# Per-item conditional mixing, then a top-four mixture-of-experts feed-forward with residual

A Trainium2 kernel in raw Bass, and a series of changes to it. Each change is traced through the code, then its result is given.

The kernel gathers one mixing matrix per item, multiplies it into `x` on the tensor engine, and keeps the result as a high and a low float32r part. The vector engine turns the router logits into four experts, weights and sorted slots per token, and the Pool engine scatters the token rows to `sent` in slot order while the shared expert runs. `rounds` then drives 24 pairs of 128-row items through a software pipeline on the sync, tensor, scalar and vector engines, with a ring of four slots in `xt` and `yo`. Pool scatters the weighted results to `result`, and these are read back, summed four per token and added to `acc`, which already holds `x` and the shared expert. Ordering between engines is by explicit semaphores; most routing steps of the vector engine are counted on `route`.

## The kernel

This version passes the check below.

~~~python
from contextlib import ExitStack
import numpy as np
import concourse.bass as bass
from concourse import mybir
ALU = mybir.AluOpType
ACT = mybir.ActivationFunctionType
AX = mybir.AxisListType
F32 = mybir.dt.float32
BF16 = mybir.dt.bfloat16
F32R = mybir.dt.float32r
I32 = mybir.dt.int32
U32 = mybir.dt.uint32
P = 128
TOP_K = 4
def adaln_ffn(nc, x, itok, cond_w, w_router, we1, we3, we2, ws1, ws3, ws2, out):
    B, C, D = x.shape
    E, _, H = we1.shape
    HS = ws1.shape[1]
    T = B * C
    KD = D // P
    TT = T // P
    Q = P // C
    HALF = T // 2
    TH = HALF // P
    NSH = HS // H
    UNITS = NSH + E
    WC = 2 * KD * H + D
    RAW = 4
    LEAD = 2
    STAY_WARM = 7
    ROUNDED = [1, 1, 1, 2, 2, 2, 2, 3]
    AMID = [0, 1, 1, 1, 1, 1, 1, 1]
    BEHIND = [0, 0, 0, 1, 1, 1, 1, 0]
    LAST = 3
    POOL_E = 2
    WARM = 8
    TILES = T * TOP_K // P
    ITEMS = TILES + E - 1
    PAIRS = (ITEMS + 1) // 2
    ITEMS_UP = 2 * PAIRS
    XW = D + 2
    RESULTS = T * TOP_K
    KEY = 2 * RESULTS
    RING = 4
    LAG = 2
    assert POOL_E + sum(ROUNDED) == E and POOL_E + sum(AMID) + sum(BEHIND) + LAST == E
    assert NSH == RAW and E % RAW == 0 and H == P and D == 2 * H and HALF == 512 and TH == 4
    with ExitStack() as ctx:
        def sb(name, shape, dt=F32):
            return ctx.enter_context(nc.sbuf_tensor(name, shape, dt))
        def sem(name):
            return ctx.enter_context(nc.semaphore(name))
        sent = nc.dram_tensor("sent", [RESULTS, XW], F32).ap()
        result = nc.dram_tensor("result", [RESULTS, D], F32).ap()
        acc = sb("acc", [P, TT, D])
        itok_all = sb("itok_all", [P, B], I32)
        chan = sb("chan", [P, Q])
        chan_i = sb("chan_i", [P, Q], I32)
        gather_idx = sb("gather_idx", [P, TT], I32)
        cond_g = sb("cond_g", [P, TT, C])
        cond_bd = sb("cond_bd", [P, TT, P])
        y_hi = sb("y_hi", [P, KD, T], F32R)
        y_lo = sb("y_lo", [P, KD, T], F32R)
        rows = sb("rows", [P, 2 * TT * XW])
        y_row = rows[:, :].rearrange("p (c t w) -> p c t w", c=2, w=XW)
        where_i = sb("where_i", [P, TT, TOP_K], I32)
        where = sb("where", [P, TT, TOP_K])
        key = sb("key", [P, TT, TOP_K])
        wr = sb("wr", [P, KD, E])
        wr_pair = sb("wr_pair", [P, KD, 2, E], F32R)
        lgt = sb("lgt", [2 * E, T])
        ident = sb("ident", [P, P])
        w_raw = sb("w_raw", [P, RAW, WC])
        w_hi = sb("w_hi", [P, E, WC], F32R)
        w_lo = sb("w_lo", [P, E, WC], F32R)
        back_in = w_lo[:, :, :].rearrange("p e n -> p (e n)")[:, 0:TT * TOP_K * D].bitcast(F32).rearrange("p (t k d) -> p t k d", t=TT, k=TOP_K)
        sil = sb("sil", [P, 2, HALF])
        g = sb("g", [P, 2, HALF])
        g_hi = sb("g_hi", [P, 2, HALF], F32R)
        g_lo = sb("g_lo", [P, 2, HALF], F32R)
        xt = sb("xt", [P, RING, 2, XW])
        yo = sb("yo", [P, RING, 2, D])
        warm = yo[:, 0, :, :].rearrange("p i d -> p (i d)")
        dest_i = sb("dest_i", [P, PAIRS, 2], I32)
        lg = sb("lg", [P, TT, E])
        lmax = sb("lmax", [P, TT])
        prob = sb("prob", [P, TT, E])
        psumv = sb("psumv", [P, TT])
        prec = sb("prec", [P, TT])
        top_v = sb("top_v", [P, TT, 8])
        top_i = sb("top_i", [P, TT, 8], U32)
        top_f = sb("top_f", [P, TT, TOP_K])
        top_w = sb("top_w", [P, TT, TOP_K])
        top_s = sb("top_s", [P, TT])
        top_r = sb("top_r", [P, TT])
        iota_i = sb("iota_i", [P, E], I32)
        iota_e = sb("iota_e", [P, E])
        pick = sb("pick", [P, TT, TOP_K, E])
        picked = sb("picked", [P, TT, TOP_K, E])
        mask = sb("mask", [P, TT, E], BF16)
        tri = sb("tri", [P, P], BF16)
        ones = sb("ones", [P, P], BF16)
        tri_e = sb("tri_e", [P, E, E])
        count = sb("count", [P, E])
        before_e = sb("before_e", [P, E, E])
        base_e = sb("base_e", [P, E])
        end_e = sb("end_e", [P, E])
        span_i = sb("span_i", [P, 2, E], I32)
        span = sb("span", [P, 2, E])
        spanned = sb("spanned", [P, E])
        base_i = sb("base_i", [P, E])
        end_i = sb("end_i", [P, E])
        ahead = sb("ahead", [P, E])
        stride = sb("stride", [P, E])
        slot_te = sb("slot_te", [P, TT, E])
        slot_i = sb("slot_i", [P, TT, TOP_K], I32)
        item_i = sb("item_i", [P, ITEMS_UP], I32)
        item = sb("item", [P, ITEMS_UP])
        ended = sb("ended", [P, ITEMS_UP, E])
        item_e = sb("item_e", [P, ITEMS_UP])
        item_key = sb("item_key", [P, PAIRS, 2], I32)
        item_t = sb("item_t", [P, ITEMS_UP])
        row_w = sb("row_w", [P, RING, 2])
        item_e_i = sb("item_e_i", [1, PAIRS + 1, 4], I32)
        item_t_i = sb("item_t_i", [1, ITEMS_UP], I32)
        gate_ps = [ctx.enter_context(nc.psum_tensor(f"gate_ps{h}", [P, HALF], F32)) for h in range(2)]
        up_ps = [ctx.enter_context(nc.psum_tensor(f"up_ps{h}", [P, HALF], F32)) for h in range(2)]
        down_ps = [[ctx.enter_context(nc.psum_tensor(f"down_ps{h}{j}", [P, HALF], F32)) for j in range(2)]
                   for h in range(2)]
        y_ps = [[gate_ps[h], up_ps[h]] for h in range(2)]
        lgt_ps = [down_ps[1][j][0:2 * E, :] for j in range(2)]
        lg_ps = down_ps[1][1]
        rank_ps = down_ps[1][1]
        row_ps = [down_ps[0][0], down_ps[0][1], gate_ps[1], up_ps[1]]
        xt_ps, gu_ps, out_ps = ([b[:, :].rearrange("p (i d) -> p i d", i=2) for b in banks] for banks in (gate_ps, up_ps, down_ps[1]))
        gt_ps = [b[:, 0:2 * P].rearrange("p (i d) -> p i d", i=2) for b in down_ps[0]]
        tx = [y[:, :, 0:HALF].rearrange("p b (i d) -> p b i d", i=2) for y in (y_hi, y_lo)]
        tg = [v[:, :, 0:2 * P].rearrange("p b (i d) -> p b i d", i=2) for v in (g_hi, g_lo)]
        t_sil, t_gated = (v[:, :, 0:2 * P].rearrange("p b (i d) -> p b i d", i=2) for v in (sil, g))
        x_in = [sem(f"x_in{h}") for h in range(2)]
        itok_in = sem("itok_in")
        wr_in = sem("wr_in")
        iota_done = sem("iota_done")
        const_done = sem("const_done")
        idx_done = sem("idx_done")
        gathered = [sem(f"gathered{h}") for h in range(2)]
        zeroed = sem("zeroed")
        bd_done = sem("bd_done")
        warm_ready = sem("warm_ready")
        cond_done = sem("cond_done")
        y_hi_done = sem("y_hi_done")
        y_lo_done = sem("y_lo_done")
        wr_hi_done = sem("wr_hi_done")
        wr_lo_done = sem("wr_lo_done")
        lgt_done = sem("lgt_done")
        lgt_out = sem("lgt_out")
        lg_done = sem("lg_done")
        row_done = sem("row_done")
        row_out = sem("row_out")
        key_done = sem("key_done")
        route = sem("route")
        exp_in = sem("exp_in")
        exp_done = sem("exp_done")
        mask_done = sem("mask_done")
        rank_done = sem("rank_done")
        slot_done = sem("slot_done")
        items_done = sem("items_done")
        token_sent = [sem(f"token_sent{k}") for k in range(TOP_K)]
        w_in = [sem(f"w_in{k}") for k in range(RAW)]
        lead_hi = sem("lead_hi")
        lead_split = sem("lead_split")
        pool_hi = sem("pool_hi")
        pool_split = sem("pool_split")
        late_hi = sem("late_hi")
        late_split = sem("late_split")
        gate_done = sem("gate_done")
        up_done = sem("up_done")
        silu_done = sem("silu_done")
        g_done = sem("g_done")
        g_hi_done = sem("g_hi_done")
        g_lo_done = sem("g_lo_done")
        down_done = sem("down_done")
        added = sem("added")
        xt_in = [sem(f"xt_in{r}") for r in range(RING)]
        t_turned = sem("t_turned")
        t_x_hi = sem("t_x_hi")
        t_x_lo = sem("t_x_lo")
        t_dest = sem("t_dest")
        t_weight = sem("t_weight")
        t_gate_up = sem("t_gate_up")
        t_silu = sem("t_silu")
        t_g = sem("t_g")
        t_g_turned = sem("t_g_turned")
        t_g_hi = sem("t_g_hi")
        t_g_lo = sem("t_g_lo")
        t_down = sem("t_down")
        t_out = sem("t_out")
        result_out = [sem(f"result_out{r}") for r in range(RING)]
        back = [sem(f"back{t}") for t in range(TT)]
        combined = sem("combined")
        out_done = sem("out_done")
        x_tiles = x.rearrange("(g q) c t -> (q c) g t", q=Q)
        out_tiles = out.rearrange("(g q) c t -> (q c) g t", q=Q)
        cond_rows = cond_w.rearrange("s c d -> (s c) d")
        def w_slot(u):
            return E - NSH + u
        def w13(w, slot, m, k):
            at = (k * 2 + m) * H
            return w[:, slot, at:at + H]
        def w2(w, slot):
            return w[:, slot, 2 * KD * H:WC]
        def of(w, e, a, b):
            return w[:, bass.ds(e, 1), a:b].rearrange("p a n -> p (a n)")
        def spread(v, n):
            return v.rearrange("p (a b) -> p a b", b=1).to_broadcast((v.shape[0], v.shape[1], n))
        def repeat(v, n):
            return v.rearrange("p (b a) -> p b a", b=1).to_broadcast((v.shape[0], n, v.shape[1]))
        START = LAG + RING
        LOOPS = (PAIRS - START) // RING
        def rounds(eng, body):
            def at(q, r):
                def pair(d):
                    a, b = (q, r - d) if r >= d else (q - 1, r - d + RING)
                    if isinstance(q, int) and not 0 <= RING * a + b < PAIRS:
                        return None
                    return a, b
                body(pair)
            for i in range(START):
                at(i // RING, i % RING)
            with eng.Fori(0, LOOPS) as m:
                for u in range(RING):
                    at(m + (START + u) // RING, (START + u) % RING)
            for i in range(START + LOOPS * RING, PAIRS + LAG):
                at(i // RING, i % RING)
        def number(pair):
            return RING * pair[0] + pair[1]
        def halves(n):
            return 1 if ITEMS % 2 and isinstance(n, int) and n == PAIRS - 1 else 2
        def reused(pair):
            return not isinstance(pair[0], int) or pair[0] > 0
        block = ctx.enter_context(nc.Block())
        @block.sync
        def _(sp):
            sp.dma_start(itok_all[:, :], itok.rearrange("(a b) -> a b", a=1).to_broadcast((P, B))).then_inc(itok_in, 16)
            for h in range(2):
                sp.dma_start(acc[:, TH * h:TH * h + TH, :], x_tiles[:, TH * h:TH * h + TH, :]).then_inc(x_in[h], 16)
            def load(k, s1, s3, s2):
                for m, s in enumerate((s1, s3)):
                    dst = w_raw[:, k, 0:2 * KD * H].rearrange("p (k m h) -> p k m h", k=KD, m=2)[:, :, m, :]
                    sp.dma_start(dst, s).then_inc(w_in[k], 16)
                sp.dma_start(w2(w_raw, k), s2).then_inc(w_in[k], 16)
            def load_expert(k, e):
                s1, s3 = (w.rearrange("e (k p) h -> e p k h", p=P)[bass.ds(e, 1)]
                          .rearrange("e p k h -> (e p) k h") for w in (we1, we3))
                load(k, s1, s3, we2[bass.ds(e, 1)].rearrange("e h d -> (e h) d"))
            for k in range(NSH):
                s1, s3 = (w.rearrange("(k p) (s h) -> s p k h", p=P, h=H)[k] for w in (ws1, ws3))
                load(k, s1, s3, ws2[k * H:(k + 1) * H, :])
            for k in range(RAW):
                if k < LEAD:
                    sp.wait_ge(lead_split, k + 1)
                else:
                    sp.wait_ge(pool_split, k - LEAD + 1)
                load_expert(k, k)
            for k in range(POOL_E):
                sp.wait_ge(pool_split, NSH - LEAD + k + 1)
                load_expert(k, RAW + k)
            for k in range(POOL_E, RAW):
                sp.wait_ge(late_split, k - POOL_E + 1)
                load_expert(k, RAW + k)
            with sp.Fori(2, E // RAW) as i:
                for k in range(RAW):
                    sp.wait_ge(late_split, (i - 1) * RAW + k - POOL_E + 1)
                    load_expert(k, i * RAW + k)
            for k in range(TOP_K):
                sp.wait_ge(token_sent[k], 16 * TT)
            sp.wait_ge(items_done, 5)
            loads = []
            def load_tiles(n):
                registers = [sp.alloc_register(f"tile{len(loads)}_{i}") for i in range(2)]
                loads.append(n)
                sp.load(registers, item_t_i[0:1, bass.ds(2 * n, 2)])
                return [sp.snap(r, donate=True, min_val=0, max_val=TILES - 1) for r in registers]
            def load_pair(pair):
                t = pair(0)
                if t is None:
                    return
                tiles = load_tiles(number(t))
                if reused(t):
                    sp.wait_ge(t_dest, number(t) - RING + 1)
                for i in range(2):
                    src = sent.rearrange("(t p) w -> t p w", p=P)[bass.ds(tiles[i], 1)].rearrange("t p w -> (t p) w")
                    sp.dma_start(xt[:, t[1], i, :], src).then_inc(xt_in[t[1]], 16)
            rounds(sp, load_pair)
            for r in range(RING):
                sp.wait_ge(result_out[r], 16 * sum(halves(n) for n in range(r, PAIRS, RING)))
            for t in range(TT):
                src = result.rearrange("(t p k) d -> t p (k d)", p=P, k=TOP_K)[t]
                sp.dma_start(back_in[:, t, :, :].rearrange("p k d -> p (k d)"), src).then_inc(back[t], 16)
        @block.gpsimd
        def _(pool):
            pool.iota(chan_i[:, :], pattern=[[-C, Q]], base=0, channel_multiplier=1).then_inc(iota_done, 1)
            pool.iota(iota_i[:, :], pattern=[[1, E]], base=0, channel_multiplier=0).then_inc(const_done, 1)
            pool.iota(item_i[:, :], pattern=[[1, ITEMS_UP]], base=0, channel_multiplier=0).then_inc(const_done, 1)
            pool.iota(where_i[:, :, :], pattern=[[TOP_K * P, TT], [1, TOP_K]], base=0, channel_multiplier=TOP_K).then_inc(const_done, 1)
            pool.memset(ident[:, :], 1.0).then_inc(const_done, 1)
            pool.memset(tri[:, :], 1.0).then_inc(const_done, 1)
            pool.memset(tri_e[:, :, :], 1.0).then_inc(const_done, 1)
            pool.memset(ones[:, :], 1.0).then_inc(const_done, 1)
            pool.wait_ge(const_done, 7)
            pool.affine_select(out=ident[:, :], in_=ident[:, :], compare_op=ALU.is_equal, fill=0.0, base=0,
                               pattern=[[-1, P]], channel_multiplier=1).then_inc(const_done, 1)
            pool.affine_select(out=tri[:, :], in_=tri[:, :], compare_op=ALU.is_gt, fill=0.0, base=0,
                               pattern=[[1, P]], channel_multiplier=-1).then_inc(const_done, 1)
            pool.affine_select(out=tri_e[:, :, :], in_=tri_e[:, :, :], compare_op=ALU.is_gt, fill=0.0, base=0,
                               pattern=[[1, E], [-1, E]], channel_multiplier=0).then_inc(const_done, 1)
            pool.wait_ge(idx_done, Q)
            for t in range(TT):
                pool.indirect_dma_start(
                    cond_g[:, t, :], None, cond_rows,
                    bass.IndirectOffsetOnAxis(ap=gather_idx[:, t:t + 1], axis=0),
                ).then_inc(gathered[t // TH], 16)
            pool.wait_ge(zeroed, 2)
            zeros = xt[:, :, :, :].rearrange("p r i w -> p (r i w)")[:, 0:WC]
            for n in range(NSH - LEAD + POOL_E):
                k, use, slot = (n + LEAD, 1, w_slot(n + LEAD)) if n < NSH - LEAD else (n + LEAD - NSH, 2, n + LEAD - NSH)
                pool.wait_ge(w_in[k], 48 * use)
                pool.tensor_tensor(w_hi[:, slot, :], w_raw[:, k, :], zeros, ALU.add).then_inc(pool_hi, 1)
                pool.wait_ge(pool_hi, n + 1)
                pool.tensor_tensor(w_lo[:, slot, :], w_raw[:, k, :], w_hi[:, slot, :].bitcast(F32), ALU.subtract).then_inc(pool_split, 1)
            pool.wait_ge(key_done, 2)
            pool.wait_ge(row_out, 8)
            pool.wait_ge(slot_done, 1)
            for k in range(TOP_K):
                if k >= 2:
                    pool.wait_ge(token_sent[k - 2], 16 * TT)
                    pool.tensor_copy(y_row[:, k % 2, :, D].bitcast(I32), key[:, :, k]).then_inc(key_done, 1)
                    pool.tensor_copy(y_row[:, k % 2, :, D + 1], top_w[:, :, k]).then_inc(key_done, 1)
                    pool.wait_ge(key_done, 2 * k)
                for t in range(TT):
                    pool.indirect_dma_start(
                        sent, bass.IndirectOffsetOnAxis(ap=slot_i[:, t, k:k + 1], axis=0),
                        y_row[:, k % 2, t, :], None,
                    ).then_inc(token_sent[k], 16)
            for n in range(PAIRS):
                r = n % RING
                pool.wait_ge(t_dest, n + 1)
                pool.wait_ge(t_out, n + 1)
                for i in range(halves(n)):
                    pool.indirect_dma_start(
                        result, bass.IndirectOffsetOnAxis(ap=dest_i[:, n, i:i + 1], axis=0),
                        yo[:, r, i, :], None, bounds_check=RESULTS - 1, oob_is_err=False,
                    ).then_inc(result_out[r], 16)
        @block.scalar
        def _(act):
            act.dma_start(wr[:, :, :], w_router.rearrange("(k p) e -> p k e", p=P)).then_inc(wr_in, 16)
            act.wait_ge(wr_in, 16)
            act.activation(wr_pair[:, :, 0, :], wr[:, :, :], ACT.Copy).then_inc(wr_hi_done, 1)
            def lead(k):
                act.wait_ge(w_in[k], 48)
                act.activation(w_hi[:, w_slot(k), :], w_raw[:, k, :], ACT.Copy).then_inc(lead_hi, 1)
            lead(0)
            lead(1)
            for h in range(2):
                for k in range(KD):
                    act.wait_ge(cond_done, KD * h + k + 1)
                    act.activation(y_hi[:, k, h * HALF:(h + 1) * HALF], y_ps[h][k][:, :], ACT.Copy).then_inc(y_hi_done, 1)
            for h in range(2):
                act.wait_ge(lgt_done, h + 1)
                act.activation(lgt[:, h * HALF:(h + 1) * HALF], lgt_ps[h], ACT.Copy).then_inc(lgt_out, 1)
            def copy_rows(j):
                act.wait_ge(row_done, j + 1)
                for c in range(2):
                    act.activation(y_row[:, c, 2 * j:2 * j + 2, 0:D], row_ps[j][:, :].rearrange("p (i d) -> p i d", i=2), ACT.Copy).then_inc(row_out, 1)
            copy_rows(0)
            act.wait_ge(exp_in, 1)
            act.activation(prob[:, :, :], lg[:, :, :], ACT.Exp).then_inc(exp_done, 1)
            for j in range(1, 4):
                copy_rows(j)
            def late(e):
                act.wait_ge(w_in[e % RAW], 48 * (e // RAW + 2))
                if e >= w_slot(0):
                    act.wait_ge(down_done, 2 * (e - w_slot(0) + 1))
                act.activation(w_hi[:, e, :], w_raw[:, e % RAW, :], ACT.Copy).then_inc(late_hi, 1)
            for s in range(2 * NSH):
                h = s % 2
                act.wait_ge(gate_done, s + 1)
                if s >= 2:
                    act.wait_ge(g_done, s - 1)
                act.activation(sil[:, h, :], gate_ps[h][:, :], ACT.Silu).then_inc(silu_done, 1)
                act.wait_ge(g_done, s + 1)
                if s >= 2:
                    act.wait_ge(down_done, s - 1)
                act.activation(g_hi[:, h, :], g[:, h, :], ACT.Copy).then_inc(g_hi_done, 1)
                first = POOL_E + sum(ROUNDED[:s])
                for e in range(first, first + ROUNDED[s]):
                    late(e)
            def pair_round(pair):
                if t := pair(2):
                    n, b, m = number(t), t[1] % 2, halves(number(t))
                    act.wait_ge(t_g_turned, n + 1)
                    act.activation(tg[0][:, b, 0:m, :], gt_ps[b][:, 0:m, :], ACT.Copy).then_inc(t_g_hi, 1)
                if t := pair(0):
                    n, b, m = number(t), t[1] % 2, halves(number(t))
                    act.wait_ge(t_turned, n + 1)
                    act.activation(tx[0][:, b, 0:m, :], xt_ps[b][:, 0:m, :], ACT.Copy).then_inc(t_x_hi, 1)
                if t := pair(1):
                    n, b, m = number(t), t[1] % 2, halves(number(t))
                    act.wait_ge(t_gate_up, n + 1)
                    act.activation(t_sil[:, b, 0:m, :], gu_ps[b][:, 0:m, 0:H], ACT.Silu).then_inc(t_silu, 1)
                if t := pair(2):
                    n, m = number(t), halves(number(t))
                    if reused(t):
                        act.wait_ge(result_out[t[1]], 32 * t[0])
                    act.wait_ge(t_down, n + 1)
                    act.wait_ge(t_weight, n + 1)
                    for i in range(m):
                        ins = act.activation(yo[:, t[1], i, :], out_ps[t[1] % 2][:, i, :], ACT.Copy, scale=row_w[:, t[1], i:i + 1])
                    ins.then_inc(t_out, 1)
            act.wait_ge(late_split, E - POOL_E)
            rounds(act, pair_round)
            for t in range(TT):
                act.wait_ge(combined, 3 * t + 3)
                act.dma_start(out_tiles[:, t, :], acc[:, t, :]).then_inc(out_done, 16)
            act.wait_ge(out_done, 16 * TT)
        @block.vector
        def _(dve):
            dve.memset(warm, 0.0).then_inc(warm_ready, 1)
            dve.wait_ge(iota_done, 1)
            dve.tensor_copy(chan[:, :], chan_i[:, :]).then_inc(route, 1)
            dve.wait_ge(route, 1)
            dve.wait_ge(itok_in, 16)
            for q in range(Q):
                r = slice(q * C, (q + 1) * C)
                dve.tensor_scalar(gather_idx[r, :], itok_all[r, q::Q], float(C), chan[r, q:q + 1], ALU.mult, ALU.add).then_inc(idx_done, 1)
            dve.memset(cond_bd[:, :, :], 0.0).then_inc(zeroed, 1)
            dve.memset(xt[:, :, :, :], 0.0).then_inc(zeroed, 1)
            dve.memset(item_e_i[:, :, :], 0).then_inc(zeroed, 1)
            dve.wait_ge(wr_hi_done, 1)
            dve.tensor_tensor(wr_pair[:, :, 1, :], wr[:, :, :], wr_pair[:, :, 0, :].bitcast(F32), ALU.subtract).then_inc(wr_lo_done, 1)
            dve.wait_ge(zeroed, 3)
            def block_diagonal(h):
                dve.wait_ge(gathered[h], 16 * TH)
                for q in range(Q):
                    r = slice(q * C, (q + 1) * C)
                    t = slice(TH * h, TH * h + TH)
                    dve.tensor_copy(cond_bd[r, t, r], cond_g[r, t, :]).then_inc(bd_done, 1)
            def rest_of_lead(k):
                dve.wait_ge(lead_hi, k + 1)
                dve.tensor_tensor(w_lo[:, w_slot(k), :], w_raw[:, k, :], w_hi[:, w_slot(k), :].bitcast(F32), ALU.subtract).then_inc(lead_split, 1)
            rest_of_lead(0)
            block_diagonal(0)
            rest_of_lead(1)
            block_diagonal(1)
            for h in range(2):
                for k in range(KD):
                    dve.wait_ge(y_hi_done, KD * h + k + 1)
                    r = slice(h * HALF, (h + 1) * HALF)
                    dve.tensor_tensor(y_lo[:, k, r], y_ps[h][k][:, :], y_hi[:, k, r].bitcast(F32), ALU.subtract).then_inc(y_lo_done, 1)
            def gated(s):
                h = s % 2
                dve.wait_ge(silu_done, s + 1)
                dve.wait_ge(up_done, s + 1)
                if s >= 2:
                    dve.wait_ge(g_hi_done, s - 1)
                    dve.wait_ge(g_lo_done, s - 1)
                dve.tensor_tensor(g[:, h, :], sil[:, h, :], up_ps[h][:, :], ALU.mult).then_inc(g_done, 1)
            done = [1]
            def step(ins):
                done[0] += 1
                ins.then_inc(route, 1)
            def chain(ins):
                step(ins)
                dve.wait_ge(route, done[0])
            dve.wait_ge(const_done, 10)
            step(dve.tensor_copy(iota_e[:, :], iota_i[:, :]))
            step(dve.tensor_copy(where[:, :, :], where_i[:, :, :]))
            step(dve.tensor_copy(item[:, :], item_i[:, :]))
            dve.wait_ge(lg_done, 1)
            lg_v = lg_ps[:, 0:TT * 2 * E].rearrange("p (t m e) -> p t m e", e=E, m=2)
            chain(dve.tensor_reduce(lg[:, :, :], lg_v.rearrange("p t m e -> p t e m"), AX.X, ALU.add))
            chain(dve.tensor_reduce(lmax[:, :], lg[:, :, :], AX.X, ALU.max))
            dve.tensor_tensor(lg[:, :, :], lg[:, :, :], spread(lmax[:, :], E), ALU.subtract).then_inc(exp_in, 1)
            dve.wait_ge(exp_done, 1)
            chain(dve.tensor_reduce(psumv[:, :], prob[:, :, :], AX.X, ALU.add))
            chain(dve.reciprocal(prec[:, :], psumv[:, :]))
            chain(dve.tensor_tensor(prob[:, :, :], prob[:, :, :], spread(prec[:, :], E), ALU.mult))
            for t in range(TT):
                step(dve.max(top_v[:, t, :], prob[:, t, :]))
            dve.wait_ge(route, done[0])
            for t in range(TT):
                step(dve.max_index(top_i[:, t, :], top_v[:, t, :], prob[:, t, :]))
            dve.wait_ge(route, done[0])
            chain(dve.tensor_copy(top_f[:, :, :], top_i[:, :, 0:TOP_K]))
            chain(dve.tensor_tensor(pick[:, :, :, :].rearrange("p t k e -> p (t k) e"), repeat(iota_e[:, :], TT * TOP_K),
                                    spread(top_f[:, :, :].rearrange("p t k -> p (t k)"), E), ALU.is_equal))
            with nc.allow_low_precision(reason="0 and 1 are exact in bfloat16"):
                dve.tensor_reduce(mask[:, :, :], pick[:, :, :, :].rearrange("p t k e -> p t e k"), AX.X, ALU.add).then_inc(mask_done, 1)
            chain(dve.scalar_tensor_tensor(out=key[:, :, :], in0=top_f[:, :, :], scalar=float(KEY), in1=where[:, :, :], op0=ALU.mult, op1=ALU.add))
            dve.tensor_copy(y_row[:, :, :, D].bitcast(I32), key[:, :, 0:2].rearrange("p t k -> p k t")).then_inc(key_done, 1)
            chain(dve.tensor_reduce(top_s[:, :], top_v[:, :, 0:TOP_K], AX.X, ALU.add))
            chain(dve.reciprocal(top_r[:, :], top_s[:, :]))
            chain(dve.tensor_scalar(top_r[:, :], top_r[:, :], TOP_K / (TOP_K + 1.0), None, ALU.mult))
            chain(dve.tensor_tensor(top_w[:, :, :], top_v[:, :, 0:TOP_K], spread(top_r[:, :], TOP_K), ALU.mult))
            dve.tensor_copy(y_row[:, :, :, D + 1], top_w[:, :, 0:2].rearrange("p t k -> p k t")).then_inc(key_done, 1)
            dve.wait_ge(rank_done, 1)
            rank_v = rank_ps[:, 0:(TT + 1) * E].rearrange("p (t e) -> p t e", e=E)
            def before(out, v):
                chain(dve.tensor_tensor(before_e[:, :, :], tri_e[:, :, :], repeat(v, E), ALU.mult))
                chain(dve.tensor_reduce(out, before_e[:, :, :], AX.X, ALU.add))
            chain(dve.tensor_copy(count[:, :], rank_v[:, TT, :]))
            before(base_e[:, :], count[:, :])
            chain(dve.tensor_tensor(slot_te[:, :, :], repeat(base_e[:, :], TT), rank_v[:, 0:TT, :], ALU.add))
            chain(dve.tensor_tensor(picked[:, :, :, :], pick[:, :, :, :],
                                    slot_te[:, :, :].rearrange("p t (a e) -> p t a e", a=1).to_broadcast((P, TT, TOP_K, E)), ALU.mult))
            with nc.allow_low_precision(reason="whole numbers"):
                dve.tensor_reduce(slot_i[:, :, :], picked[:, :, :, :], AX.X, ALU.add).then_inc(slot_done, 1)
            def spans():
                chain(dve.tensor_tensor(end_e[:, :], base_e[:, :], count[:, :], ALU.add))
                step(dve.tensor_copy(span_i[:, 0, :], base_e[:, :]))
                chain(dve.tensor_scalar(span_i[:, 1, :], end_e[:, :], float(P - 1), None, ALU.add))
                chain(dve.tensor_scalar(span_i[:, :, :], span_i[:, :, :], P.bit_length() - 1, None, ALU.logical_shift_right))
                chain(dve.tensor_copy(span[:, :, :], span_i[:, :, :]))
                chain(dve.tensor_tensor(spanned[:, :], span[:, 1, :], span[:, 0, :], ALU.subtract))
                chain(dve.scalar_tensor_tensor(out=count[:, :], in0=count[:, :], scalar=1.0, in1=spanned[:, :], op0=ALU.min, op1=ALU.mult))
                before(base_i[:, :], count[:, :])
                step(dve.tensor_tensor(end_i[:, :], base_i[:, :], count[:, :], ALU.add))
                step(dve.memset(stride[:, :], 0.0))
                chain(dve.tensor_tensor(ahead[:, :], span[:, 0, :], base_i[:, :], ALU.subtract))
                chain(dve.tensor_tensor(stride[:, 0:E - 1], ahead[:, 1:E], ahead[:, 0:E - 1], ALU.subtract))
            def experts_of_items():
                chain(dve.tensor_tensor(ended[:, :, :], repeat(end_i[:, :], ITEMS_UP), spread(item[:, :], E), ALU.is_le))
                chain(dve.tensor_reduce(item_e[:, :], ended[:, :, :], AX.X, ALU.add))
                pair_e = item_e[0:1, :].rearrange("p (n i) -> p n i", i=2)
                dve.tensor_scalar(item_e_i[:, 0:PAIRS, 0:2], pair_e, float(E - 1), None, ALU.min).then_inc(items_done, 1)
                dve.tensor_scalar(item_e_i[:, 1:PAIRS + 1, 2:4], pair_e, float(E - 1), None, ALU.min).then_inc(items_done, 1)
                dve.tensor_scalar(item_key[:, :, :], item_e[:, :].rearrange("p (n i) -> p n i", i=2), float(KEY), None, ALU.mult).then_inc(items_done, 1)
            def tiles_of_items():
                chain(dve.tensor_tensor(ended[:, :, :], ended[:, :, :], repeat(stride[:, :], ITEMS_UP), ALU.mult))
                chain(dve.tensor_reduce(item_t[:, :], ended[:, :, :], AX.X, ALU.add))
                dve.tensor_tensor(item_t[:, :], item_t[:, :], item[:, :], ALU.add).then_inc(items_done, 1)
                dve.wait_ge(items_done, 4)
                dve.tensor_scalar(item_t_i[:, :], item_t[0:1, :], float(TILES - 1), None, ALU.min).then_inc(items_done, 1)
            gated(0)
            def late(e):
                dve.wait_ge(late_hi, e - POOL_E + 1)
                dve.tensor_tensor(w_lo[:, e, :], w_raw[:, e % RAW, :], w_hi[:, e, :].bitcast(F32), ALU.subtract).then_inc(late_split, 1)
            for s in range(2 * NSH):
                h = s % 2
                if s:
                    gated(s)
                first = POOL_E + sum(AMID[:s]) + sum(BEHIND[:s])
                for e in range(first, first + AMID[s]):
                    late(e)
                dve.wait_ge(g_hi_done, s + 1)
                if s >= 2:
                    dve.wait_ge(down_done, s - 1)
                dve.tensor_tensor(g_lo[:, h, :], g[:, h, :], g_hi[:, h, :].bitcast(F32), ALU.subtract).then_inc(g_lo_done, 1)
                if s == 1:
                    spans()
                elif s == 2:
                    experts_of_items()
                elif s == 3:
                    tiles_of_items()
                for e in range(first + AMID[s], first + AMID[s] + BEHIND[s]):
                    late(e)
            late(E - 3)
            for h in range(2):
                dve.wait_ge(down_done, 2 * NSH - 1 + h)
                for j in range(2):
                    t = TH * h + 2 * j
                    dve.scalar_tensor_tensor(out=acc[:, t:t + 2, :], in0=down_ps[h][j][:, :].rearrange("p (i d) -> p i d", i=2),
                                             scalar=1.0 / (TOP_K + 1), in1=acc[:, t:t + 2, :], op0=ALU.mult, op1=ALU.add).then_inc(added, 1)
                late(E - 2 + h)
            def pair_round(pair):
                if t := pair(2):
                    n, b, m = number(t), t[1] % 2, halves(number(t))
                    dve.wait_ge(t_g_hi, n + 1)
                    dve.tensor_tensor(tg[1][:, b, 0:m, :], gt_ps[b][:, 0:m, :], tg[0][:, b, 0:m, :].bitcast(F32), ALU.subtract).then_inc(t_g_lo, 1)
                if t := pair(0):
                    n, r, b, m = number(t), t[1], t[1] % 2, halves(number(t))
                    dve.wait_ge(t_x_hi, n + 1)
                    dve.tensor_tensor(tx[1][:, b, 0:m, :], xt_ps[b][:, 0:m, :], tx[0][:, b, 0:m, :].bitcast(F32), ALU.subtract).then_inc(t_x_lo, 1)
                    dve.tensor_copy(row_w[:, r, 0:m], xt[:, r, 0:m, D + 1]).then_inc(t_weight, 1)
                    dest = dest_i[:, bass.ds(n, 1), 0:m].rearrange("p a i -> p (a i)")
                    keys = xt[:, r, 0:m, D].bitcast(I32)
                    dve.tensor_tensor(dest, keys, item_key[:, bass.ds(n, 1), 0:m].rearrange("p a i -> p (a i)"), ALU.bitwise_xor).then_inc(t_dest, 1)
                if t := pair(1):
                    n, b, m = number(t), t[1] % 2, halves(number(t))
                    dve.wait_ge(t_silu, n + 1)
                    dve.tensor_tensor(t_gated[:, b, 0:m, :], t_sil[:, b, 0:m, :], gu_ps[b][:, 0:m, H:2 * H], ALU.mult).then_inc(t_g, 1)
            rounds(dve, pair_round)
            for t in range(TT):
                half = yo[:, t % RING, :, :]
                dve.wait_ge(back[t], 16)
                dve.tensor_tensor(half, back_in[:, t, 0:2, :], back_in[:, t, 2:4, :], ALU.add).then_inc(combined, 1)
                dve.wait_ge(combined, 3 * t + 1)
                dve.tensor_tensor(half[:, 0, :], half[:, 0, :], half[:, 1, :], ALU.add).then_inc(combined, 1)
                dve.wait_ge(combined, 3 * t + 2)
                dve.tensor_tensor(acc[:, t, :], acc[:, t, :], half[:, 0, :], ALU.add).then_inc(combined, 1)
        @block.tensor
        def _(pe):
            pe.wait_ge(warm_ready, 1)
            for i in range(WARM):
                pe.matmul(row_ps[0][:, :], warm[:, 0:P], warm, start=True, stop=True)
            for h in range(2):
                pe.wait_ge(x_in[h], 16)
                pe.wait_ge(bd_done, Q * (h + 1))
                for k in range(KD):
                    for t in range(TH * h, TH * h + TH):
                        c = (t % TH) * P
                        last = pe.matmul(y_ps[h][k][:, c:c + P], acc[:, t, k * P:(k + 1) * P], cond_bd[:, t, :],
                                         start=True, stop=True)
                    last.then_inc(cond_done, 1)
            pe.wait_ge(wr_hi_done, 1)
            pe.wait_ge(wr_lo_done, 1)
            for h in range(2):
                n = 0
                for k in range(KD):
                    for y, ready in ((y_hi, y_hi_done), (y_lo, y_lo_done)):
                        pe.wait_ge(ready, KD * h + k + 1)
                        last = pe.matmul(lgt_ps[h], wr_pair[:, k, :, :].rearrange("p m e -> p (m e)"), y[:, k, h * HALF:(h + 1) * HALF],
                                         start=(n == 0), stop=(n == 2 * KD - 1))
                        n += 1
                last.then_inc(lgt_done, 1)
            def token_rows(j):
                for i in range(2):
                    last = pe.matmul(row_ps[j][:, i * D:(i + 1) * D], cond_bd[:, 2 * j + i, :], acc[:, 2 * j + i, :], start=True, stop=True)
                last.then_inc(row_done, 1)
            token_rows(0)
            pe.wait_ge(const_done, 10)
            pe.wait_ge(lgt_out, 2)
            for t in range(TT):
                last = pe.transpose(lg_ps[:, t * 2 * E:(t + 1) * 2 * E], lgt[:, t * P:(t + 1) * P], ident[0:2 * E, 0:2 * E])
            last.then_inc(lg_done, 1)
            for j in range(1, 4):
                token_rows(j)
            def ranks():
                pe.wait_ge(mask_done, 1)
                m = mask[:, :, :].rearrange("p t e -> p (t e)")
                pe.matmul(rank_ps[:, 0:TT * E], tri[:, :], m, start=True, stop=False, skip_group_check=True)
                for t in range(TT):
                    n = TT - t
                    last = pe.matmul(rank_ps[:, (t + 1) * E:(TT + 1) * E].rearrange("p (n e) -> p n e", e=E), ones[:, :],
                                     repeat(mask[:, t, :], n), start=False, stop=(t == TT - 1), skip_group_check=True)
                last.then_inc(rank_done, 1)
            def down(s):
                h, k = s % 2, w_slot(s // 2)
                pe.wait_ge(g_hi_done, s + 1)
                pe.wait_ge(g_lo_done, s + 1)
                if s < 2:
                    pe.wait_ge(row_out, 4)
                if s == 1:
                    pe.wait_ge(slot_done, 1)
                for j in range(2):
                    for i in range(2):
                        c = (2 * j + i) * P
                        for m, (a, b) in enumerate([(g_hi, w_hi), (g_hi, w_lo), (g_lo, w_hi)]):
                            last = pe.matmul(down_ps[h][j][:, i * D:(i + 1) * D], a[:, h, c:c + P], w2(b, k), start=(s < 2 and m == 0 and i == 0),
                                             stop=(s >= 2 * NSH - 2 and m == 2), skip_group_check=True)
                last.then_inc(down_done, 1)
            for s in range(2 * NSH):
                h, u = s % 2, s // 2
                if h == 0:
                    if u < LEAD:
                        pe.wait_ge(lead_split, u + 1)
                    else:
                        pe.wait_ge(pool_split, u - LEAD + 1)
                if s == 1:
                    ranks()
                    pe.wait_ge(row_out, 8)
                for m, (ps, free, ready) in enumerate([(gate_ps, silu_done, gate_done), (up_ps, g_done, up_done)]):
                    if s >= 2:
                        pe.wait_ge(free, s - 1)
                    n = 0
                    for kd in range(KD):
                        for a, b in [(w_hi, y_hi), (w_hi, y_lo), (w_lo, y_hi)]:
                            last = pe.matmul(ps[h][:, :], w13(a, w_slot(u), m, kd), b[:, kd, h * HALF:(h + 1) * HALF],
                                             start=(n == 0), stop=(n == 3 * KD - 1))
                            n += 1
                    last.then_inc(ready, 1)
                if s:
                    down(s - 1)
            down(2 * NSH - 1)
            def load_experts(at):
                registers = [pe.alloc_register(f"expert{len(loads)}_{i}") for i in range(4)]
                loads.append(at)
                pe.load(registers, item_e_i[0:1, bass.ds(at, 1), :].rearrange("p a n -> p (a n)"))
                return [pe.snap(r, donate=True, min_val=0, max_val=E - 1) for r in registers]
            loads = []
            def pair_round(pair):
                if t := pair(0):
                    r, b = t[1], t[1] % 2
                    pe.wait_ge(xt_in[r], t[0] * 32 + 32)
                    for i in range(halves(number(t))):
                        for k in range(KD):
                            last = pe.transpose(xt_ps[b][:, i, k * P:(k + 1) * P], xt[:, r, i, k * P:(k + 1) * P], ident[:, :])
                    last.then_inc(t_turned, 1)
                if pair(1) or pair(2):
                    experts = load_experts(number(pair(1)) if pair(1) else number(pair(2)) + 1)
                if t := pair(2):
                    n, b = number(t), t[1] % 2
                    pe.wait_ge(t_g, n + 1)
                    for i in range(halves(number(t))):
                        last = pe.transpose(gt_ps[b][:, i, :], t_gated[:, b, i, :], ident[:, :])
                    last.then_inc(t_g_turned, 1)
                if t := pair(1):
                    n, b = number(t), t[1] % 2
                    pe.wait_ge(t_x_lo, n + 1)
                    for i in range(halves(number(t))):
                        m = 0
                        for k in range(KD):
                            for a, w in [(0, w_hi), (1, w_hi), (0, w_lo)]:
                                last = pe.matmul(gu_ps[b][:, i, :], tx[a][:, b, i, k * P:(k + 1) * P], of(w, experts[i], k * 2 * H, (k + 1) * 2 * H),
                                                 start=(m == 0), stop=(m == 3 * KD - 1))
                                m += 1
                    last.then_inc(t_gate_up, 1)
                if t := pair(2):
                    n, b = number(t), t[1] % 2
                    pe.wait_ge(t_g_lo, n + 1)
                    for i in range(halves(number(t))):
                        for m, (a, w) in enumerate([(0, w_hi), (1, w_hi), (0, w_lo)]):
                            last = pe.matmul(out_ps[b][:, i, :], tg[a][:, b, i, :], of(w, experts[2 + i], 2 * KD * H, WC), start=(m == 0), stop=(m == 2))
                    last.then_inc(t_down, 1)
            pe.wait_ge(added, 2)
            for i in range(STAY_WARM):
                pe.matmul(down_ps[0][1][:, :], warm[:, 0:P], warm, start=True, stop=True)
            pe.wait_ge(items_done, 2)
            pe.wait_ge(late_split, E - POOL_E)
            pe.wait_ge(pool_split, NSH - LEAD + POOL_E)
            pe.wait_ge(added, 4)
            rounds(pe, pair_round)
    return nc
_INS = ["x", "itok_B_1_198", "L0_cond_weights", "L0_ffn_w_router", "L0_ffn_we1", "L0_ffn_we3", "L0_ffn_we2",
        "L0_ffn_ws1", "L0_ffn_ws3", "L0_ffn_ws2"]
def kernel(**inputs):
    import concourse.bacc as bacc
    from concourse.bass_utils import run_bass_kernel_spmd
    nc = bacc.Bacc("TRN2", target_bir_lowering=False, num_devices=1)
    arrays, args = {}, []
    for name in _INS:
        a = np.ascontiguousarray(inputs[name])
        arrays[f"in_{name}"] = a
        args.append(nc.dram_tensor(f"in_{name}", a.shape, mybir.dt.from_np(a.dtype), kind="ExternalInput").ap())
    out = nc.dram_tensor("out", inputs["x"].shape, F32, kind="ExternalOutput").ap()
    adaln_ffn(nc, *args, out)
    return run_bass_kernel_spmd(nc, [arrays], core_ids=[0]).results[0]["out"]
~~~

## The check

Each version is built for the chip and then run in the instruction-level simulator with its race detector on. The run must end, and the outputs must be finite and agree with the reference within bounds. A version can fail by a data race (a PSUM bank conflict among them), a semaphore race, a deadlock, NaN or inf, wrong values, a read of memory that it has not written, or a refusal by the build. The simulator fills memory that was never written with NaN and refuses most reads of bytes that still belong to an earlier tile.

## Change 1, to the kernel above

~~~diff
--- before.py
+++ after.py
@@ -338,6 +338,8 @@
                     pool.tensor_copy(y_row[:, k % 2, :, D + 1], top_w[:, :, k]).then_inc(key_done, 1)
                     pool.wait_ge(key_done, 2 * k)
                 for t in range(TT):
+                    if k == 0 and t == TH:
+                        pool.wait_ge(slot_done, 2)
                     pool.indirect_dma_start(
                         sent, bass.IndirectOffsetOnAxis(ap=slot_i[:, t, k:k + 1], axis=0),
                         y_row[:, k % 2, t, :], None,
@@ -345,8 +347,8 @@
             for n in range(PAIRS):
                 r = n % RING
                 pool.wait_ge(t_dest, n + 1)
-                pool.wait_ge(t_out, n + 1)
                 for i in range(halves(n)):
+                    pool.wait_ge(t_out, 2 * n + i + 1)
                     pool.indirect_dma_start(
                         result, bass.IndirectOffsetOnAxis(ap=dest_i[:, n, i:i + 1], axis=0),
                         yo[:, r, i, :], None, bounds_check=RESULTS - 1, oob_is_err=False,
@@ -415,8 +417,7 @@
                     act.wait_ge(t_down, n + 1)
                     act.wait_ge(t_weight, n + 1)
                     for i in range(m):
-                        ins = act.activation(yo[:, t[1], i, :], out_ps[t[1] % 2][:, i, :], ACT.Copy, scale=row_w[:, t[1], i:i + 1])
-                    ins.then_inc(t_out, 1)
+                        act.activation(yo[:, t[1], i, :], out_ps[t[1] % 2][:, i, :], ACT.Copy, scale=row_w[:, t[1], i:i + 1]).then_inc(t_out, 1)
             act.wait_ge(late_split, E - POOL_E)
             rounds(act, pair_round)
             for t in range(TT):
@@ -487,34 +488,47 @@
             chain(dve.tensor_tensor(prob[:, :, :], prob[:, :, :], spread(prec[:, :], E), ALU.mult))
             for t in range(TT):
                 step(dve.max(top_v[:, t, :], prob[:, t, :]))
-            dve.wait_ge(route, done[0])
+            largest = done[0]
+            step(dve.tensor_reduce(top_s[:, :], top_v[:, :, 0:TOP_K], AX.X, ALU.add))
+            dve.wait_ge(route, largest)
             for t in range(TT):
                 step(dve.max_index(top_i[:, t, :], top_v[:, t, :], prob[:, t, :]))
-            dve.wait_ge(route, done[0])
-            chain(dve.tensor_copy(top_f[:, :, :], top_i[:, :, 0:TOP_K]))
-            chain(dve.tensor_tensor(pick[:, :, :, :].rearrange("p t k e -> p (t k) e"), repeat(iota_e[:, :], TT * TOP_K),
-                                    spread(top_f[:, :, :].rearrange("p t k -> p (t k)"), E), ALU.is_equal))
+            found = done[0]
+            dve.wait_ge(route, largest + 1)
+            step(dve.reciprocal(top_r[:, :], top_s[:, :]))
+            dve.wait_ge(route, found)
+            step(dve.tensor_copy(top_f[:, :, :], top_i[:, :, 0:TOP_K]))
+            dve.wait_ge(route, found + 1)
+            step(dve.scalar_tensor_tensor(out=top_w[:, :, :], in0=top_v[:, :, 0:TOP_K], scalar=TOP_K / (TOP_K + 1.0),
+                                          in1=spread(top_r[:, :], TOP_K), op0=ALU.mult, op1=ALU.mult))
+            dve.wait_ge(route, found + 2)
+            step(dve.tensor_tensor(pick[:, :, :, :].rearrange("p t k e -> p (t k) e"), repeat(iota_e[:, :], TT * TOP_K),
+                                   spread(top_f[:, :, :].rearrange("p t k -> p (t k)"), E), ALU.is_equal))
+            step(dve.scalar_tensor_tensor(out=key[:, :, :], in0=top_f[:, :, :], scalar=float(KEY), in1=where[:, :, :], op0=ALU.mult, op1=ALU.add))
+            dve.wait_ge(route, found + 4)
             with nc.allow_low_precision(reason="0 and 1 are exact in bfloat16"):
                 dve.tensor_reduce(mask[:, :, :], pick[:, :, :, :].rearrange("p t k e -> p t e k"), AX.X, ALU.add).then_inc(mask_done, 1)
-            chain(dve.scalar_tensor_tensor(out=key[:, :, :], in0=top_f[:, :, :], scalar=float(KEY), in1=where[:, :, :], op0=ALU.mult, op1=ALU.add))
+            dve.wait_ge(route, found + 5)
             dve.tensor_copy(y_row[:, :, :, D].bitcast(I32), key[:, :, 0:2].rearrange("p t k -> p k t")).then_inc(key_done, 1)
-            chain(dve.tensor_reduce(top_s[:, :], top_v[:, :, 0:TOP_K], AX.X, ALU.add))
-            chain(dve.reciprocal(top_r[:, :], top_s[:, :]))
-            chain(dve.tensor_scalar(top_r[:, :], top_r[:, :], TOP_K / (TOP_K + 1.0), None, ALU.mult))
-            chain(dve.tensor_tensor(top_w[:, :, :], top_v[:, :, 0:TOP_K], spread(top_r[:, :], TOP_K), ALU.mult))
             dve.tensor_copy(y_row[:, :, :, D + 1], top_w[:, :, 0:2].rearrange("p t k -> p k t")).then_inc(key_done, 1)
             dve.wait_ge(rank_done, 1)
             rank_v = rank_ps[:, 0:(TT + 1) * E].rearrange("p (t e) -> p t e", e=E)
             def before(out, v):
                 chain(dve.tensor_tensor(before_e[:, :, :], tri_e[:, :, :], repeat(v, E), ALU.mult))
                 chain(dve.tensor_reduce(out, before_e[:, :, :], AX.X, ALU.add))
-            chain(dve.tensor_copy(count[:, :], rank_v[:, TT, :]))
-            before(base_e[:, :], count[:, :])
+            before(base_e[:, :], rank_v[:, TT, :])
             chain(dve.tensor_tensor(slot_te[:, :, :], repeat(base_e[:, :], TT), rank_v[:, 0:TT, :], ALU.add))
-            chain(dve.tensor_tensor(picked[:, :, :, :], pick[:, :, :, :],
-                                    slot_te[:, :, :].rearrange("p t (a e) -> p t a e", a=1).to_broadcast((P, TT, TOP_K, E)), ALU.mult))
-            with nc.allow_low_precision(reason="whole numbers"):
-                dve.tensor_reduce(slot_i[:, :, :], picked[:, :, :, :], AX.X, ALU.add).then_inc(slot_done, 1)
+            for h in range(2):
+                r = slice(TH * h, TH * h + TH)
+                step(dve.tensor_tensor(picked[:, r, :, :], pick[:, r, :, :],
+                                       slot_te[:, r, :].rearrange("p t (a e) -> p t a e", a=1).to_broadcast((P, TH, TOP_K, E)), ALU.mult))
+                if h == 0:
+                    step(dve.tensor_copy(count[:, :], rank_v[:, TT, :]))
+                    dve.wait_ge(route, done[0] - 1)
+                else:
+                    dve.wait_ge(route, done[0])
+                with nc.allow_low_precision(reason="whole numbers"):
+                    dve.tensor_reduce(slot_i[:, r, :], picked[:, r, :, :], AX.X, ALU.add).then_inc(slot_done, 1)
             def spans():
                 chain(dve.tensor_tensor(end_e[:, :], base_e[:, :], count[:, :], ALU.add))
                 step(dve.tensor_copy(span_i[:, 0, :], base_e[:, :]))
@@ -651,7 +665,7 @@
                 if s < 2:
                     pe.wait_ge(row_out, 4)
                 if s == 1:
-                    pe.wait_ge(slot_done, 1)
+                    pe.wait_ge(slot_done, 2)
                 for j in range(2):
                     for i in range(2):
                         c = (2 * j + i) * P
~~~

The change gives `t_out` one increment per activation, splits the `slot_i` computation into two halves with `slot_done` counting to 2, and regroups the routing chain under explicit `route` counts. Two things are to be checked: whether every `dve.max` write to `top_v` is waited for before the `tensor_reduce` into `top_s` reads it, and whether `count` is copied from `rank_v` before `down(1)` overwrites that bank.

`done[0]` is 9 after the chain that scales `prob`, and the vector engine has waited for `route` at 9. The eight `step(dve.max(top_v[:, t, :], prob[:, t, :]))` calls bring the issued count to 17, but `step` adds no wait. `largest = done[0]` only records 17. The next instruction is `step(dve.tensor_reduce(top_s[:, :], top_v[:, :, 0:TOP_K], AX.X, ALU.add))`, and `dve.wait_ge(route, largest)` stands after it.

The reduce therefore reads the first four values of every tile of `top_v` with `route` waited for only at 9. The Trainium skill's page "VectorE: DVE Perf Modes" says that the drain between two vector operations does not make a read after a write safe. The read of `top_v` is unordered against the `dve.max` writes.

The `count` copy is a `step` in the pass `h == 0`. In the pass `h == 1`, `dve.wait_ge(route, done[0])` covers it before the second reduce raises `slot_done` to 2, which `down(1)` awaits. That place holds, but the race on `top_v` comes earlier.

Verdict: it fails with a data race.

Result: the version failed with a data race.

~~~text
RaceCondition: Single-core race (core 0)
READ(top_v) without proper synchronization with prior op WRITE(top_v) which is DVE instruction #34, but this READ is only synchronized with DVE instructions through #33.
Prior Instruction I-1081 : DVE Max wait:S[route]>=9 out=[dt.float32@top_v_set:[[64, 128], [1, 8]]] in=[dt.float32@prob_set:[[128, 128], [1, 16]]]  update:S[route]++1
Current Instruction I-1089 : DVE TensorReduce out=[dt.float32@top_s_set:[[8, 128], [1, 8]]] in=[dt.float32@top_v_set:[[64, 128], [8, 8], [1, 4]]] op=AluOpType.add axis=AxisListType.X  update:S[route]++1
~~~

## Change 2, to the kernel above

~~~diff
--- before.py
+++ after.py
@@ -272,8 +272,6 @@
                 for k in range(RAW):
                     sp.wait_ge(late_split, (i - 1) * RAW + k - POOL_E + 1)
                     load_expert(k, i * RAW + k)
-            for k in range(TOP_K):
-                sp.wait_ge(token_sent[k], 16 * TT)
             sp.wait_ge(items_done, 5)
             loads = []
             def load_tiles(n):
@@ -286,6 +284,9 @@
                 if t is None:
                     return
                 tiles = load_tiles(number(t))
+                if isinstance(t[0], int) and t == (0, 0):
+                    for k in range(TOP_K):
+                        sp.wait_ge(token_sent[k], 16 * TT)
                 if reused(t):
                     sp.wait_ge(t_dest, number(t) - RING + 1)
                 for i in range(2):
~~~

The change moves the sync engine's waits on `token_sent` from before the `items_done` wait into `load_pair`, after the first pair's tile numbers are loaded. Two things are to be checked: whether the condition on `t` places all `token_sent` waits ahead of the first DMA that reads `sent`, and whether `items_done` alone orders the register load from `item_t_i` after its last write.

`rounds(sp, load_pair)` begins with `for i in range(START)`, whose first call is `at(0, 0)`, and `pair(0)` gives `(0, 0)` there. Later calls give other tuples or `None`, and inside `eng.Fori` the first element is not an int. The condition is true once, in the first call, ahead of both `sp.dma_start(xt[:, t[1], i, :], src)`. Each `token_sent[k]` gets 16 from each of 8 scatters, so `16 * TT`, which is 128, means that all of them have completed. Every later read of `sent` follows in the same stream. Between the old and the new place stand only the `items_done` wait and a register load, and neither touches `sent`.

`items_done` has five increments: two for `item_e_i`, one each for `item_key`, `item_t` and `item_t_i`. `dve.wait_ge(items_done, 4)` precedes the fifth, the only write of `item_t_i`. Waiting for 5 therefore orders the load after that write, which fills all 48 entries.

The scatters wait for `key_done`, `row_out`, `slot_done` and earlier `token_sent`. None of these needs a tile load, so no circle forms.

Verdict: it passes the check.

Result: the version passed the check.

## Change 3, on top of change 2

~~~diff
--- before.py
+++ after.py
@@ -339,6 +339,8 @@
                     pool.tensor_copy(y_row[:, k % 2, :, D + 1], top_w[:, :, k]).then_inc(key_done, 1)
                     pool.wait_ge(key_done, 2 * k)
                 for t in range(TT):
+                    if k == 0 and t == TH:
+                        pool.wait_ge(slot_done, 2)
                     pool.indirect_dma_start(
                         sent, bass.IndirectOffsetOnAxis(ap=slot_i[:, t, k:k + 1], axis=0),
                         y_row[:, k % 2, t, :], None,
@@ -346,8 +348,8 @@
             for n in range(PAIRS):
                 r = n % RING
                 pool.wait_ge(t_dest, n + 1)
-                pool.wait_ge(t_out, n + 1)
                 for i in range(halves(n)):
+                    pool.wait_ge(t_out, 2 * n + i + 1)
                     pool.indirect_dma_start(
                         result, bass.IndirectOffsetOnAxis(ap=dest_i[:, n, i:i + 1], axis=0),
                         yo[:, r, i, :], None, bounds_check=RESULTS - 1, oob_is_err=False,
@@ -416,8 +418,7 @@
                     act.wait_ge(t_down, n + 1)
                     act.wait_ge(t_weight, n + 1)
                     for i in range(m):
-                        ins = act.activation(yo[:, t[1], i, :], out_ps[t[1] % 2][:, i, :], ACT.Copy, scale=row_w[:, t[1], i:i + 1])
-                    ins.then_inc(t_out, 1)
+                        act.activation(yo[:, t[1], i, :], out_ps[t[1] % 2][:, i, :], ACT.Copy, scale=row_w[:, t[1], i:i + 1]).then_inc(t_out, 1)
             act.wait_ge(late_split, E - POOL_E)
             rounds(act, pair_round)
             for t in range(TT):
@@ -509,13 +510,19 @@
             def before(out, v):
                 chain(dve.tensor_tensor(before_e[:, :, :], tri_e[:, :, :], repeat(v, E), ALU.mult))
                 chain(dve.tensor_reduce(out, before_e[:, :, :], AX.X, ALU.add))
-            chain(dve.tensor_copy(count[:, :], rank_v[:, TT, :]))
-            before(base_e[:, :], count[:, :])
+            before(base_e[:, :], rank_v[:, TT, :])
             chain(dve.tensor_tensor(slot_te[:, :, :], repeat(base_e[:, :], TT), rank_v[:, 0:TT, :], ALU.add))
-            chain(dve.tensor_tensor(picked[:, :, :, :], pick[:, :, :, :],
-                                    slot_te[:, :, :].rearrange("p t (a e) -> p t a e", a=1).to_broadcast((P, TT, TOP_K, E)), ALU.mult))
-            with nc.allow_low_precision(reason="whole numbers"):
-                dve.tensor_reduce(slot_i[:, :, :], picked[:, :, :, :], AX.X, ALU.add).then_inc(slot_done, 1)
+            for h in range(2):
+                r = slice(TH * h, TH * h + TH)
+                step(dve.tensor_tensor(picked[:, r, :, :], pick[:, r, :, :],
+                                       slot_te[:, r, :].rearrange("p t (a e) -> p t a e", a=1).to_broadcast((P, TH, TOP_K, E)), ALU.mult))
+                if h == 0:
+                    step(dve.tensor_copy(count[:, :], rank_v[:, TT, :]))
+                    dve.wait_ge(route, done[0] - 1)
+                else:
+                    dve.wait_ge(route, done[0])
+                with nc.allow_low_precision(reason="whole numbers"):
+                    dve.tensor_reduce(slot_i[:, r, :], picked[:, r, :, :], AX.X, ALU.add).then_inc(slot_done, 1)
             def spans():
                 chain(dve.tensor_tensor(end_e[:, :], base_e[:, :], count[:, :], ALU.add))
                 step(dve.tensor_copy(span_i[:, 0, :], base_e[:, :]))
@@ -652,7 +659,7 @@
                 if s < 2:
                     pe.wait_ge(row_out, 4)
                 if s == 1:
-                    pe.wait_ge(slot_done, 1)
+                    pe.wait_ge(slot_done, 2)
                 for j in range(2):
                     for i in range(2):
                         c = (2 * j + i) * P
~~~

The change increments `t_out` once per activation, computes `slot_i` in two halves with `slot_done` counting to 2, and takes `base_e` directly from `rank_v`. Two things are to be checked: whether `2 * n + i + 1` on `t_out` names the activation that filled `yo[:, r, i, :]`, and whether all reads of `rank_v`, the later `count` copy included, finish before `slot_done` reaches 2.

`ITEMS` is 47, so pairs 0 to 22 have two halves and pair 23 has one. The scalar engine makes its copies in pair order, each with `.then_inc(t_out, 1)`, so copy `i` of pair `n` is increment `2 * n + i + 1`. Its queue is strict FIFO by the Trainium skill's page "PSUM — Partial Sum Buffer". `pool.wait_ge(t_out, 2 * n + i + 1)` stands directly ahead of scatter `i`, so `yo[:, r, i, :]` is written when it is read. The last wait asks for 47, the total.

`rank_v` is read by the product in `before`, by the sum into `slot_te` and by the `count` copy. The first two are `chain` calls. The copy is step 37, and the first `slot_i` reduce waits only for 36, so the copy may still be open there. The second reduce follows a wait for 38, which covers it, and only then does `slot_done` reach 2. `down(1)` waits for 2 before it writes `down_ps[1][1]`.

Pool reads `slot_i` tiles 0 to 3 after `slot_done` 1 and waits for 2 at `t == TH`, so both halves are ordered.

Verdict: it passes the check.

Result: the version passed the check.

## Change 4, on top of change 3

~~~diff
--- before.py
+++ after.py
@@ -33,6 +33,7 @@
     BEHIND = [0, 0, 0, 1, 1, 1, 1, 0]
     LAST = 3
     POOL_E = 2
+    POOL_TILE = 3
     WARM = 8
     TILES = T * TOP_K // P
     ITEMS = TILES + E - 1
@@ -197,7 +198,7 @@
         t_out = sem("t_out")
         result_out = [sem(f"result_out{r}") for r in range(RING)]
         back = [sem(f"back{t}") for t in range(TT)]
-        combined = sem("combined")
+        combined = [sem(f"combined{t}") for t in range(TT)]
         out_done = sem("out_done")
         x_tiles = x.rearrange("(g q) c t -> (q c) g t", q=Q)
         out_tiles = out.rearrange("(g q) c t -> (q c) g t", q=Q)
@@ -238,6 +239,17 @@
             return 1 if ITEMS % 2 and isinstance(n, int) and n == PAIRS - 1 else 2
         def reused(pair):
             return not isinstance(pair[0], int) or pair[0] > 0
+        def combine(eng, t):
+            half = yo[:, t % RING, :, :]
+            eng.wait_ge(back[t], 16)
+            eng.tensor_tensor(half, back_in[:, t, 0:2, :], back_in[:, t, 2:4, :], ALU.add).then_inc(combined[t], 1)
+            eng.wait_ge(combined[t], 1)
+            eng.tensor_tensor(half[:, 0, :], half[:, 0, :], half[:, 1, :], ALU.add).then_inc(combined[t], 1)
+            eng.wait_ge(combined[t], 2)
+            eng.tensor_tensor(acc[:, t, :], acc[:, t, :], half[:, 0, :], ALU.add).then_inc(combined[t], 1)
+        def store(eng, t):
+            eng.wait_ge(combined[t], 3)
+            eng.dma_start(out_tiles[:, t, :], acc[:, t, :]).then_inc(out_done, 16)
         block = ctx.enter_context(nc.Block())
         @block.sync
         def _(sp):
@@ -298,6 +310,7 @@
             for t in range(TT):
                 src = result.rearrange("(t p k) d -> t p (k d)", p=P, k=TOP_K)[t]
                 sp.dma_start(back_in[:, t, :, :].rearrange("p k d -> p (k d)"), src).then_inc(back[t], 16)
+            store(sp, POOL_TILE)
         @block.gpsimd
         def _(pool):
             pool.iota(chan_i[:, :], pattern=[[-C, Q]], base=0, channel_multiplier=1).then_inc(iota_done, 1)
@@ -354,6 +367,7 @@
                         result, bass.IndirectOffsetOnAxis(ap=dest_i[:, n, i:i + 1], axis=0),
                         yo[:, r, i, :], None, bounds_check=RESULTS - 1, oob_is_err=False,
                     ).then_inc(result_out[r], 16)
+            combine(pool, POOL_TILE)
         @block.scalar
         def _(act):
             act.dma_start(wr[:, :, :], w_router.rearrange("(k p) e -> p k e", p=P)).then_inc(wr_in, 16)
@@ -422,8 +436,8 @@
             act.wait_ge(late_split, E - POOL_E)
             rounds(act, pair_round)
             for t in range(TT):
-                act.wait_ge(combined, 3 * t + 3)
-                act.dma_start(out_tiles[:, t, :], acc[:, t, :]).then_inc(out_done, 16)
+                if t != POOL_TILE:
+                    store(act, t)
             act.wait_ge(out_done, 16 * TT)
         @block.vector
         def _(dve):
@@ -492,18 +506,24 @@
             dve.wait_ge(route, done[0])
             for t in range(TT):
                 step(dve.max_index(top_i[:, t, :], top_v[:, t, :], prob[:, t, :]))
-            dve.wait_ge(route, done[0])
-            chain(dve.tensor_copy(top_f[:, :, :], top_i[:, :, 0:TOP_K]))
-            chain(dve.tensor_tensor(pick[:, :, :, :].rearrange("p t k e -> p (t k) e"), repeat(iota_e[:, :], TT * TOP_K),
-                                    spread(top_f[:, :, :].rearrange("p t k -> p (t k)"), E), ALU.is_equal))
+            found = done[0]
+            step(dve.tensor_reduce(top_s[:, :], top_v[:, :, 0:TOP_K], AX.X, ALU.add))
+            dve.wait_ge(route, found)
+            step(dve.tensor_copy(top_f[:, :, :], top_i[:, :, 0:TOP_K]))
+            dve.wait_ge(route, found + 1)
+            step(dve.reciprocal(top_r[:, :], top_s[:, :]))
+            dve.wait_ge(route, found + 2)
+            step(dve.tensor_tensor(pick[:, :, :, :].rearrange("p t k e -> p (t k) e"), repeat(iota_e[:, :], TT * TOP_K),
+                                   spread(top_f[:, :, :].rearrange("p t k -> p (t k)"), E), ALU.is_equal))
+            dve.wait_ge(route, found + 3)
+            step(dve.scalar_tensor_tensor(out=top_w[:, :, :], in0=top_v[:, :, 0:TOP_K], scalar=TOP_K / (TOP_K + 1.0),
+                                          in1=spread(top_r[:, :], TOP_K), op0=ALU.mult, op1=ALU.mult))
+            step(dve.scalar_tensor_tensor(out=key[:, :, :], in0=top_f[:, :, :], scalar=float(KEY), in1=where[:, :, :], op0=ALU.mult, op1=ALU.add))
+            dve.wait_ge(route, found + 4)
             with nc.allow_low_precision(reason="0 and 1 are exact in bfloat16"):
                 dve.tensor_reduce(mask[:, :, :], pick[:, :, :, :].rearrange("p t k e -> p t e k"), AX.X, ALU.add).then_inc(mask_done, 1)
-            chain(dve.scalar_tensor_tensor(out=key[:, :, :], in0=top_f[:, :, :], scalar=float(KEY), in1=where[:, :, :], op0=ALU.mult, op1=ALU.add))
+            dve.wait_ge(route, found + 6)
             dve.tensor_copy(y_row[:, :, :, D].bitcast(I32), key[:, :, 0:2].rearrange("p t k -> p k t")).then_inc(key_done, 1)
-            chain(dve.tensor_reduce(top_s[:, :], top_v[:, :, 0:TOP_K], AX.X, ALU.add))
-            chain(dve.reciprocal(top_r[:, :], top_s[:, :]))
-            chain(dve.tensor_scalar(top_r[:, :], top_r[:, :], TOP_K / (TOP_K + 1.0), None, ALU.mult))
-            chain(dve.tensor_tensor(top_w[:, :, :], top_v[:, :, 0:TOP_K], spread(top_r[:, :], TOP_K), ALU.mult))
             dve.tensor_copy(y_row[:, :, :, D + 1], top_w[:, :, 0:2].rearrange("p t k -> p k t")).then_inc(key_done, 1)
             dve.wait_ge(rank_done, 1)
             rank_v = rank_ps[:, 0:(TT + 1) * E].rearrange("p (t e) -> p t e", e=E)
@@ -599,13 +619,8 @@
                     dve.tensor_tensor(t_gated[:, b, 0:m, :], t_sil[:, b, 0:m, :], gu_ps[b][:, 0:m, H:2 * H], ALU.mult).then_inc(t_g, 1)
             rounds(dve, pair_round)
             for t in range(TT):
-                half = yo[:, t % RING, :, :]
-                dve.wait_ge(back[t], 16)
-                dve.tensor_tensor(half, back_in[:, t, 0:2, :], back_in[:, t, 2:4, :], ALU.add).then_inc(combined, 1)
-                dve.wait_ge(combined, 3 * t + 1)
-                dve.tensor_tensor(half[:, 0, :], half[:, 0, :], half[:, 1, :], ALU.add).then_inc(combined, 1)
-                dve.wait_ge(combined, 3 * t + 2)
-                dve.tensor_tensor(acc[:, t, :], acc[:, t, :], half[:, 0, :], ALU.add).then_inc(combined, 1)
+                if t != POOL_TILE:
+                    combine(dve, t)
         @block.tensor
         def _(pe):
             pe.wait_ge(warm_ready, 1)
~~~

The change moves one output tile's combine to the Pool engine and its store to the sync queue, gives each tile its own `combined` semaphore, and reorders the routing steps. Two things are to be checked: whether the `found + n` waits on `route` cover every routing operand, and whether each `yo[:, t % RING, :, :]` slot used by `combine` is ordered between the two engines.

`found` is 25 after the eight `max_index` steps. The steps after it are `top_s` 26, `top_f` 27, `top_r` 28, `pick` 29, `top_w` 30 and `key` 31. `top_s` reads `top_v`, covered by the wait for 17. The waits for 25, 26, 27 and 28 precede the readers of `top_i`, `top_s`, `top_f` and `top_r`; 29 precedes the mask reduce and 31 the copies into `y_row`. Every routing operand is covered.

`combine` takes `half = yo[:, t % RING, :, :]` with `RING` 4. Pool runs tile 3 and the vector engine runs the other seven, so slot 3 serves tile 3 on Pool and tile 7 on the vector engine. Pool's third instruction still reads `half[:, 0, :]`. The vector engine's first instruction for tile 7 writes the whole slot after `eng.wait_ge(back[t], 16)` alone.

`back[7]` belongs to a load issued after the `result_out` waits and before `store(sp, POOL_TILE)`, so it says nothing about Pool's combine. Only the sync queue waits for `combined[3]` at 3. The write of `yo` slot 3 is unordered against Pool's read.

Verdict: it fails with a data race.

Result: the version failed with a data race.

~~~text
RaceCondition: Single-core race (core 0)
WRITE(yo) without proper synchronization with prior op READ(yo) which is Pool instruction #118, but this WRITE is only synchronized with Pool instructions through #60.
Prior Instruction I-747 :  PL TensorTensor wait:S[combined3]>=2 out=[dt.float32@acc_set+768:[[2048, 128], [1, 256]]] in=[dt.float32@acc_set+768:[[2048, 128], [1, 256]], dt.float32@yo_set+1536:[[2048, 128], [1, 256]]] op=AluOpType.add  update:S[combined3]++1
Current Instruction I-1454 : DVE TensorTensor wait:S[back7]>=16 out=[dt.float32@yo_set+1536:[[2048, 128], [1, 512]]] in=[dt.float32@w_lo_set+7168:[[12288, 128], [1, 512]], dt.float32@w_lo_set+7680:[[12288, 128], [1, 512]]] op=AluOpType.add  update:S[combined7]++1
~~~

## Change 5, to the kernel above

~~~diff
--- before.py
+++ after.py
@@ -415,8 +415,7 @@
                     act.wait_ge(t_down, n + 1)
                     act.wait_ge(t_weight, n + 1)
                     for i in range(m):
-                        ins = act.activation(yo[:, t[1], i, :], out_ps[t[1] % 2][:, i, :], ACT.Copy, scale=row_w[:, t[1], i:i + 1])
-                    ins.then_inc(t_out, 1)
+                        act.activation(yo[:, t[1], i, :], out_ps[t[1] % 2][:, i, :], ACT.Copy, scale=row_w[:, t[1], i:i + 1]).then_inc(t_out, 1)
             act.wait_ge(late_split, E - POOL_E)
             rounds(act, pair_round)
             for t in range(TT):
~~~

The change attaches a `t_out` increment to each scaled copy into `yo`, where before only a pair's last copy carried one. Two things are to be checked: whether `pool.wait_ge(t_out, n + 1)` implies that both halves of pair n in `yo` are written before the scatter to `result` reads them, and whether the `result_out` counts still guard reuse of each `yo` slot.

The scalar engine makes two copies for every pair but the last, and each now carries `.then_inc(t_out, 1)`, so copy `i` of pair `n` is increment `2 * n + i + 1`. Pool still waits once per pair with `pool.wait_ge(t_out, n + 1)` and then issues `halves(n)` scatters.

For pair 0 the wait asks for 1, and the copy into `yo[:, 0, 0, :]` alone supplies it. The copy into `yo[:, 0, 1, :]` is increment 2, which nothing on Pool's queue awaits before the scatter with `i` equal to 1. `t_dest` does not help, since the vector engine raises it in the round of `pair(0)`, two rounds before the copies of `pair(2)`. The scatter can read that half of `yo` before its write is done. The gap widens from there: pair 1's wait for 2 is met by pair 0 alone.

Each scatter adds 16 to `result_out[r]`, and `act.wait_ge(result_out[t[1]], 32 * t[0])` counts two per earlier use of the slot. That guard keeps a slot from being overwritten during its scatters, but it does not order a scatter after the copy it needs.

Verdict: it fails with a data race.

Result: the version failed with a data race.

~~~text
RaceCondition: Single-core race (core 0)
READ(yo) without proper synchronization with prior op WRITE(yo) which is Activation instruction #57, but this READ is only synchronized with Activation instructions through #56. The current op is SDMA packets on SWDGE queue 0 (qPoolDynamic) engines 0,1,2,3,4,5,6,7,8,9,10,11,12,13,14,15 (#41 on engine 0).
Prior Instruction I-843 : ACT Activation out=[dt.float32@yo_set+256:[[2048, 128], [1, 256]]] in=[dt.float32@down_ps10_set+256:[[512, 128], [1, 256]], 0, dt.float32@row_w_set+1:[[8, 128], [1, 1]], 0] func=ActivationFunctionType.Copy  update:S[t_out]++1
[cut]
~~~
